# A change to a kernel

A Trainium2 kernel in Tile. Each change is traced through the code before it is run; then its result is given, and at the end why.

## The inputs

From the reference program:

~~~python
kernel_name = 'mk_xattn_seq_d2_seqx_r4_93c8c7'
~~~

The reference program's inputs, by name, type and shape:

~~~text
x: float32 [4, 512, 320]
ctx_768: float32 [4, 1601, 192]
L0_xattn_n1_g: float32 [320]
L0_xattn_n1_b: float32 [320]
L0_xattn_q1: float32 [320, 320]
L0_xattn_k1: float32 [320, 320]
L0_xattn_v1: float32 [320, 320]
L0_xattn_o1_w: float32 [320, 320]
L0_xattn_o1_b: float32 [320]
L0_xattn_n2_g: float32 [320]
L0_xattn_n2_b: float32 [320]
L0_xattn_q2: float32 [320, 320]
L0_xattn_k2: float32 [192, 320]
L0_xattn_v2: float32 [192, 320]
L0_xattn_o2_w: float32 [320, 320]
L0_xattn_o2_b: float32 [320]
L0_xattn_n3_g: float32 [320]
L0_xattn_n3_b: float32 [320]
L0_xattn_ff_w1: float32 [320, 2560]
L0_xattn_ff_b1: float32 [2560]
L0_xattn_ff_w2: float32 [1280, 320]
L0_xattn_ff_b2: float32 [320]
L1_xattn_n1_g: float32 [320]
L1_xattn_n1_b: float32 [320]
L1_xattn_q1: float32 [320, 320]
L1_xattn_k1: float32 [320, 320]
L1_xattn_v1: float32 [320, 320]
L1_xattn_o1_w: float32 [320, 320]
L1_xattn_o1_b: float32 [320]
L1_xattn_n2_g: float32 [320]
L1_xattn_n2_b: float32 [320]
L1_xattn_q2: float32 [320, 320]
L1_xattn_k2: float32 [192, 320]
L1_xattn_v2: float32 [192, 320]
L1_xattn_o2_w: float32 [320, 320]
L1_xattn_o2_b: float32 [320]
L1_xattn_n3_g: float32 [320]
L1_xattn_n3_b: float32 [320]
L1_xattn_ff_w1: float32 [320, 2560]
L1_xattn_ff_b1: float32 [2560]
L1_xattn_ff_w2: float32 [1280, 320]
L1_xattn_ff_b2: float32 [320]
~~~

## The kernel

This version passes the check below. Parts that the changes do not touch are left out, as marked.

~~~python
from collections import deque
from contextlib import ExitStack
import concourse.bass as bass
import concourse.tile as tile
from concourse import mybir
from concourse.masks import make_identity
from concourse._compat import with_exitstack
F32 = mybir.dt.float32
F32R = mybir.dt.float32r
I32 = mybir.dt.int32
AF = mybir.ActivationFunctionType
ALU = mybir.AluOpType
AX = mybir.AxisListType
PSUM = bass.MemoryType.PSUM
B, N, D = 4, 512, 320
S2, CTX = 1601, 192
H, DH = 20, 16
FF = 4 * D
L = 2
EPS = 1e-5
P = 128
NQ = N // P
G, HG = 5, 4
GD = HG * DH
SLOT = 32
GT = GD // SLOT
VW = DH + 1
NC2 = (S2 + P - 1) // P
DK = [(0, 0, 112), (1, 112, 112), (2, 224, 96)]
CK = [(0, 0, 96), (1, 96, 96)]
KB = CTX // 32
QT = (NC2 - 1) * 32
TAIL = S2 - 4 * QT
PIECE = (QT + 32) // 4
NHC = FF // P
AHEAD = 8
PARTS = [(0, 2 * HG), (2 * HG, H)]
FK = [(0, 0, P), (1, P, P)]
REST = D - 2 * P
NAMES = (
# ... lines 41 to 43 left out
    def __init__(self):
        self.at = {"PE": 0.0, "ACT": 0.0, "DVE": 0.0}
        self.free = [i * 1e-6 for i in range(8)]
        self.ready = [0.0] * 8
        self.bank_of = {}
        self.tiles = {}
        self.mode = None
        self.opens = {}
    def first(self):
        i = min(range(8), key=lambda i: self.free[i])
        assert self.free[i] < 1e8, self.bank_of
        return i
    def give(self, i, t):
        self.bank_of = {n: k for n, k in self.bank_of.items() if k != i}
        self.bank_of[t.tensor.name] = i
        self.opens[i] = self.free[i]
        self.free[i] = 1e9
    def unread(self, t):
        b = self.bank_of[t.tensor.name]
        self.free[b] = self.ready[b]
    def see(self, r):
        i = r.ins
        kind = type(i).__name__
        banks = {self.bank_of.get(x.bass_ap.tensor.name) for x in list(i.ins) + list(i.outs) if hasattr(x, "bass_ap")}
        banks.discard(None)
        sizes = []
        for x in list(i.outs) + list(i.ins):
            if hasattr(x, "bass_ap"):
                n = 1
                for _, k in list(x.ap)[1:]:
                    n *= k
                sizes.append(n)
        if kind == "InstMatmult":
            (b,) = banks
            mode = tuple(i.tile_size or (P, P))
            if mode != self.mode:
                self.at["PE"] = max([self.at["PE"], *self.tiles.values()]) + 0.25
                self.tiles, self.mode = {}, mode
            pos = tuple(i.tile_position or (0, 0))
            self.at["PE"] = max(self.at["PE"], self.opens.get(b, 0.0) + 0.1)
            one = i.ins[0].dtype == F32R
            cost = max(sizes[0] * (1 if one else 4) / 2280, 0.06)
            self.tiles[pos] = max(self.tiles.get(pos, 0.0), self.at["PE"]) + cost
            self.ready[b] = self.tiles[pos]
            return r
        eng = "ACT" if "Activat" in str(i.engine) else "DVE"
        n = max(sizes)
        cost, more, late = (0.112 + n / 1400, 0.14, 0.1) if eng == "ACT" else (0.042 + n / 960, 0.12, 0.17)
        start = max([self.at[eng]] + [self.ready[b] + late for b in banks])
        self.at[eng] = start + cost
        for b in banks:
            self.free[b] = start + cost + more
        return r
def slices(n, k):
    out, at = [], 0
    for i in range(k):
        w = n // k + (i < n % k)
        out.append((at, w))
        at += w
    return out
@with_exitstack
def kernel_body(ctx: ExitStack, tc: tile.TileContext, x, context, ws, out):
    nc = tc.nc
    dma = nc.sync.dma_start
    const = ctx.enter_context(tc.tile_pool(name="const", bufs=1))
    wpool = ctx.enter_context(tc.tile_pool(name="weights", bufs=1))
    one = ctx.enter_context(tc.tile_pool(name="one", bufs=1))
    two = ctx.enter_context(tc.tile_pool(name="two", bufs=2))
    three = ctx.enter_context(tc.tile_pool(name="three", bufs=3))
    dram = ctx.enter_context(tc.tile_pool(name="dram", bufs=1, space=bass.MemoryType.DRAM))
    ps = ctx.enter_context(tc.tile_pool(name="ps", bufs=1, space=PSUM))
    pace_of = Pace()
    see = pace_of.see
    def bank(name, shape=(P, 512)):
        i = pace_of.first()
        t = ps.tile(list(shape), F32, tag=f"bank{i}", name=name)
        pace_of.give(i, t)
        return t
    ctx.enter_context(tc.manual_schedule())
    ident = const.tile([P, P], F32, name="ident")
    make_identity(nc, ident)
    columns_of = const.tile([P, NC2 * H * VW + SLOT - VW], F32, name="vals")
    nc.gpsimd.memset(columns_of, 1.0)
    vals = columns_of[:, : NC2 * H * VW].rearrange("p (c h w) -> p c h w", h=H, w=VW)
    nmax = [const.tile([P, HG * NQ], F32, name=f"nmax{i}") for i in range(2)]
    kbuf = [const.tile([P, 4 * QT + P], F32, name=f"kT{i}") for i in range(4)]
    qbuf = [const.tile([P, 2, 2, N // 2], F32, name=f"q{i}") for i in range(4)]
    mrows = [const.tile([P, N], F32, name=f"m{i}") for i in range(2)]
    for m in mrows:
        nc.gpsimd.memset(m, 0.0)
    units_of = const.tile([P, P], F32, name="units")
    nc.gpsimd.memset(units_of, 1.0)
    fill = qbuf[3][:, 0].rearrange("p e n -> p (e n)")
    see(nc.vector.memset(fill, 1.0))
    xs = [const.tile([P, NQ, D], F32, name=f"x{b}") for b in range(B)]
    loaded = {}
    def load_x(b):
        src = x[b].rearrange("(c p) d -> p c d", p=P)
        def part(t):
            dma(out=xs[b][:, t], in_=src[:, t])
            loaded[b] = clock["round"] if t == NQ - 1 else 1 << 30
        return [lambda t=t: part(t) for t in range(NQ)]
    wself = wpool.tile([P, 9 * D], F32, name="wself")
    wq1, wk1, wv1 = (wself[:, i * 3 * D : (i + 1) * 3 * D].rearrange("p (k d) -> p k d", d=D) for i in range(3))
    wo = wpool.tile([P, 3, D], F32, name="wo")
    w1 = wpool.tile([P, 2, 2 * FF], F32, name="w1")
# ... lines 150 to 154 left out
    w1r = wpool.tile([P, FF], F32, name="w1r")
    w2 = wpool.tile([P, NHC, D], F32, name="w2")
# ... lines 157 to 164 left out
    own = const.tile([P, 7, N], F32, name="pr")
# ... lines 166 to 171 left out
    def place():
        these = places[at_place["kind"]]
        at_place["i"] = (at_place["i"] + 1) % len(these)
        return these[at_place["i"]]
    b1 = wpool.tile([P, 2 * NHC], F32, name="b1")
    brow = [wpool.tile([P, D], F32, name=f"brow{i}") for i in range(2)]
    lng = [wpool.tile([P, 3], F32, name=f"lng{i}") for i in range(3)]
    lnb = [wpool.tile([P, 3], F32, name=f"lnb{i}") for i in range(3)]
    loads = deque()
    def now(fs):
        for f in fs:
            f()
    def load_rows(t, w, chunks):
        return [lambda k=k, at=at, n=n: dma(out=t[:n, k, :], in_=w[at : at + n, :]) for k, at, n in chunks]
    def load_columns(t, v, chunks):
        with nc.allow_non_contiguous_dma(reason="a vector's elements go to partitions"):
            for k, at, n in chunks:
                dma(out=t[:n, k : k + 1], in_=v[at : at + n].rearrange("(p o) -> p o", o=1))
    def load_row(t, v):
        dma(out=t, in_=v.rearrange("(o d) -> o d", o=1).to_broadcast([P, D]))
    def load_bias(l, i):
        if i > 2:
            l, i = l + 1, i - 3
        if l < L:
            load_row(brow[(3 * l + i) % 2], ws[l][("o1_b", "o2_b", "ff_b2")[i]])
    def load_norm(l, i):
        for t, v in ((lng[i], ws[l][f"n{i + 1}_g"]), (lnb[i], ws[l][f"n{i + 1}_b"])):
            load_columns(t, v, FK if i == 2 else DK)
            if i == 2:
                for half in range(2):
                    load_columns(t[half * REST :], v, [(2, 2 * P, REST)])
    def load_self(l):
        return [lambda: load_norm(l, 0)] + [
            f for t, n in ((wq1, "q1"), (wk1, "k1"), (wv1, "v1")) for f in load_rows(t, ws[l][n], DK)
        ]
    def load_out(l, name):
        return load_rows(wo, ws[l][name], DK)
    def load_cross(l):
        def quarter(t, n, i):
            dma(out=t[i * 32 : (i + 1) * 32], in_=ws[l][n].rearrange("(k p) d -> p k d", p=32))
        return (
            [lambda: load_norm(l, 1)]
            + load_rows(wq2, ws[l]["q2"], DK)
            + load_rows(wv2, ws[l]["v2"], CK)
            + [lambda t=t, n=n, i=i: quarter(t, n, i) for t, n in ((wk_q, "k2"), (wv_q, "v2")) for i in range(4)]
        )
    def load_ff(l):
        def small():
            load_norm(l, 2)
            with nc.allow_non_contiguous_dma(reason="a vector's elements go to partitions"):
                dma(out=b1, in_=ws[l]["ff_b1"].rearrange("(c p) -> p c", p=P))
        return [small]
    def load_first(l):
        def last_rows(half):
            dma(
                out=w1r[half * REST : (half + 1) * REST, :],
                in_=ws[l]["ff_w1"][2 * P :, half * FF : (half + 1) * FF],
            )
        n = 2 * FF // 5
        second = ws[l]["ff_w2"].rearrange("(c p) f -> p c f", p=P)
        return (
            [
                lambda k=k, at=at, c=c: dma(out=w1[:, k, c : c + n], in_=ws[l]["ff_w1"][at : at + P, c : c + n])
                for k, at, _ in FK
                for c in range(0, 2 * FF, n)
            ]
            + [lambda half=half: last_rows(half) for half in range(2)]
            + [lambda c=c: dma(out=w2[:, c : c + 2], in_=second[:, c : c + 2]) for c in range(0, NHC, 2)]
        )
    class Unit:
        def __init__(self, l, kind, b, g):
            self.l, self.kind, self.b, self.g = l, kind, b, g
            self.cross = kind == "cross"
            self.nkeys = S2 if self.cross else N
            self.nch = (self.nkeys + P - 1) // P
            self.cols = [c * P for c in range(self.nch)]
            if self.cross:
                self.cols = [c % 4 * QT + c // 4 * P for c in range(self.nch - 1)] + [4 * QT]
            self.keyed = False
            self.slots = []
            self.kwhen = self.qwhen = None
            self.vmade = [0, 0]
            self.made = {"q": 0, "k": 0, "kv": 0}
            self.scored = 0
            self.valued = 0
            self.steps = 2 * self.nch if kind != "ff" else 2 * NHC + NQ
            self.before = self.other = None
            self.early = False
            self.own = {}
            self.pairs = self.hT = self.q = self.kvT = None
    units = []
    for l in range(L):
        for kind in ("self", "cross"):
            for b in range(B):
                for g in range(G):
                    units.append(Unit(l, kind, b, g))
        for b in range(B):
            units.append(Unit(l, "ff", b, 0))
    at = 0
    for i, u in enumerate(units):
        u.i = i
        u.start = at
        at += u.steps
    attn = [u for u in units if u.kind != "ff"]
    for i, u in enumerate(attn):
        u.n = i
        u.before = attn[i - 1] if i else None
        u.m = (i % (2 * B * G)) % (B * G)
        u.early = u.cross and u.m == 0
        if u.cross:
            u.kT, u.k0 = kbuf[(1, 2, 0, 3)[u.m % 4]], 0
            u.other = attn[i - (6 if u.m == 1 else 3 if u.m == 2 else 4)] if u.m else None
        else:
            part = u.m % 4 if u.m < B * G - 1 else 0
            u.kT, u.k0 = (kbuf[0], part * N) if part < 3 else (kbuf[2], 0)
            u.other = attn[i - 3] if u.m == B * G - 1 else attn[i - 4] if u.m > 3 or u.m == 3 and u.l else None
        u.qbuf = qbuf[i % 4]
        u.mrow = mrows[i % 2]
    chains = {n: deque() for n in ("divide", "project", "slots", "norm", "context", "early", "proj", "values")}
    clock = {"round": 0, "credit": 0.0, "lights": 0, "slots": 0, "tiles": None}
    ALIKE = ("project", "early", "proj", "values")
    LIGHT = 0.01
    stage = [0] * B
    start = {"on": True}
    def step_bank(shape, name):
        return bank(name, shape)
    def warm(n):
        ps = step_bank([P, 512], "wps")
        for _ in range(n):
            see(nc.tensor.matmul(ps[:, : 4 * P], lhsT=ident, rhs=fill, start=True, stop=True))
        pace_of.unread(ps)
    def yes():
        return True
    def add(chain, cost, f, due, ready=yes, soon=yes):
        chains[chain].append((cost if isinstance(cost, tuple) else (cost,), due, ready, soon, f))
    def late_by(n):
        if clock["tiles"] is None or sum(chains[n][0][0]) < 0.1:
            return 0
        return 0 if (n in ALIKE) == clock["tiles"] else 3
    def pick():
        heads = [
            (q[0][1] + late_by(n), n)
            for n, q in chains.items()
            if q and q[0][2]() and q[0][3]() and (q[0][0][0] != LIGHT or clock["lights"])
        ]
        return min(heads)[1] if heads else None
    def run(chain):
        costs, _, ready, _, f = chains[chain].popleft()
        assert ready(), chain
        f()
        clock["credit"] -= sum(costs)
    def pace():
        todo = []
        for q in chains.values():
            due = 1 << 30
            for costs, d, *_ in reversed(q):
                due = min(due, d)
                todo.append((due, sum(costs)))
        most = total = 0.0
        for due, cost in sorted(todo):
            total += cost
            most = max(most, total / max(1, due - clock["round"]))
        return most
    def next_cost():
        name = pick()
        return None if name is None else sum(chains[name][0][0])
    def tick():
        clock["round"] += 1
        clock["credit"] = max(-2.0, min(4.0, clock["credit"] + pace()))
    def steps(beside, lights=1):
        tick()
        clock["lights"], clock["slots"] = lights, 4
        clock["tiles"] = True if beside is None else None
        done = 0
        while True:
            name = pick()
            if name is None:
                break
            cost = sum(chains[name][0][0])
            if cost >= 0.1:
                share = (2.2, 1.1) if beside else (9.0, 9.0) if beside is False else (0.5, 0.75, 1.5)
                least = cost * share[done] if done < len(share) else 3.0
                if clock["credit"] < (3.0 if beside is False else least):
                    break
                done += 1
                if clock["tiles"] is not None:
                    clock["tiles"] = name in ALIKE
            run(name)
            if cost == LIGHT:
                clock["lights"] -= 1
            clock["slots"] -= name == "slots"
        clock["tiles"] = None
    def until(test, name):
        while not test():
            assert chains[name], name
            run(name)
    def guess_root(var):
        a, h, y, z = (two.tile([P, NQ], F32, tag=f"root{i}", name=f"root{i}") for i in range(4))
        see(nc.vector.tensor_scalar(a, var, EPS, None, ALU.add))
        see(nc.vector.tensor_scalar(
            z.bitcast(I32), a.bitcast(I32), 1, None, ALU.logical_shift_right
        ))
        see(nc.vector.tensor_scalar(y.bitcast(I32), z.bitcast(I32), -1, 0x5F3759DF, ALU.mult, ALU.add))
        eng = nc.vector if start["on"] else nc.gpsimd
        eng.tensor_scalar(h, a, -0.5, None, ALU.mult)
        return h, y, z
    def better_root(h, y, z):
        eng = nc.vector if start["on"] else nc.gpsimd
        eng.tensor_tensor(z, y, y, ALU.mult)
        eng.tensor_tensor(z, z, h, ALU.mult)
        eng.tensor_scalar(z, z, 1.5, None, ALU.add)
        eng.tensor_tensor(y, y, z, ALU.mult)
    hn_used = []
    readers = []
    def may_overwrite():
        return len(readers) < 2 or readers[-2]()
    def add_norm(l, b, i, put, done, due):
        xb = xs[b]
        s = {}
        def stats(t):
            if t == 0:
                hn_used.append(b)
                s["mv"] = two.tile([P, NQ, 2], F32, tag="mv", name="mv")
            st = three.tile([P, 6], F32, tag="st6", name="st6")
            see(nc.vector.bn_stats(st, xb[:, t, :]))
            see(nc.vector.bn_aggr(s["mv"][:, t, :], st))
        def root(step):
            if step == 0:
                s["root"] = guess_root(s["mv"][:, :, 1])
                s["rstd"] = s["root"][1]
            for _ in range(step + 1):
                better_root(*s["root"])
            s["round"] = clock["round"]
        def normalise(t):
            if t == 0:
                s["hn"] = one.tile([P, NQ, D + REST], F32, tag="hn", name="hn")
            for to, at, n in ((0, 0, D), (D, D - REST, REST))[: 1 + i // 2]:
                see(nc.vector.tensor_scalar(
                    s["hn"][:, t, to : to + n], xb[:, t, at : at + n],
                    s["mv"][:, t, 0:1], s["rstd"][:, t : t + 1], ALU.subtract, ALU.mult,
                ))
            s["round"] = clock["round"]
        def turn(k, at, n):
            if k == 0:
                s["hT"] = two.tile([P, 3, N], F32, tag="hT", name="hT")
                readers.append(done)
            ps = step_bank([P, N], "hps")
            n += REST if n == REST else 0
            for t in range(NQ):
                see(nc.tensor.transpose(ps[:n, t * P : (t + 1) * P], s["hn"][:, t, at : at + n], ident))
            if start["on"] and k == 1:
                see(nc.vector.tensor_scalar(
                    s["hT"][:n, k, :], ps[:n, :],
                    lng[i][:n, k : k + 1], lnb[i][:n, k : k + 1], ALU.mult, ALU.add,
                ))
            else:
                see(nc.scalar.activation(
                    s["hT"][:n, k, :], ps[:n, :], AF.Identity,
                    bias=lnb[i][:n, k : k + 1], scale=lng[i][:n, k : k + 1],
                ))
            for t in ((0,), (1,), (2, 3))[k]:
                nc.gpsimd.tensor_tensor(xb[:, t, :], xb[:, t, :], brow[(3 * l + i) % 2], ALU.add)
            if k == 2:
                hn_used.pop()
                put(s["hT"])
        for t in range(NQ):
            add(
                "norm", LIGHT, lambda t=t: stats(t), due - 22 + t,
                (lambda: stage[b] == 3 * l + i and not hn_used and b in loaded) if t == 0 else yes,
                (lambda: b == 0 or clock["round"] >= loaded[b] + 5) if t == 0 else yes,
            )
        for step in range(2):
            add(
                "norm", 0.0 if step else LIGHT, lambda step=step: root(step), due - 18 + step, yes,
                (lambda: clock["round"] > s["round"]) if step else yes,
            )
        for t in range(NQ):
            add(
                "norm", LIGHT, lambda t=t: normalise(t), due - 13 + t, yes,
                (lambda: clock["round"] >= s["round"] + 1) if t == 0 else yes,
            )
        for k, at, n in (DK if i < 2 else FK + [(2, 2 * P, REST)]):
            add(
                "norm", 0.58, lambda k=k, at=at, n=n: turn(k, at, n), due - 6 + 2 * k,
                may_overwrite if k == 0 else yes, lambda: clock["round"] >= s["round"] + 1,
            )
    CGRP = [(c0, min(2, NC2 - c0)) for c0 in range(0, NC2, 2)]
    ctx_in = {}
    def load_context(b, i):
        c0, n = CGRP[i]
        t = ctx_room[i % 2]
        rows = min(S2, (c0 + n) * P) - c0 * P
        full = rows // P
        if full:
            dma(
                out=t[:, :full, :],
                in_=context[b, c0 * P : (c0 + full) * P, :].rearrange("(c p) d -> p c d", p=P),
            )
        if rows % P:
            see(nc.vector.memset(t[rows % P // SLOT * SLOT :, full, :], 0.0))
            dma(out=t[: rows % P, full, :], in_=context[b, (c0 + full) * P : S2, :])
        ctx_in[b, i] = t, clock["round"]
    saved = [dram.tile([P, KB, QT + 32], F32, name=f"ctxT{b}") for b in range(B)]
    saved_tail = [dram.tile([CK[0][2], 2, TAIL], F32, name=f"tail{b}") for b in range(B)]
    def add_context(l, b, put, due, free):
        s = {}
        def tiles():
            s["cT"] = one.tile([P, KB, QT + 32], F32, tag="ctxT", name="ctxT")
            s["tail"] = one.tile([CK[0][2], 2, TAIL], F32, tag="tail", name="tail")
        def later(n):
            return lambda: clock["round"] >= s["round"] + n
        def load(k):
            if k == 0:
                tiles()
                dma(out=s["tail"], in_=saved_tail[b])
            dma(out=s["cT"][:, k : k + 2, :], in_=saved[b][:, k : k + 2, :])
            s["round"] = clock["round"]
        def save(k):
            dma(out=saved[b][:, k, :], in_=s["cT"][:, k, :])
            s["round"] = clock["round"]
        if l:
            for k in range(0, KB, 2):
                add("context", 0.0, lambda k=k: load(k), due - 14 + k, free if k == 0 else yes, later(2) if k else yes)
            add("context", 0.0, lambda: put(s), due - 2, yes, later(4))
            return
        def turn(i):
            if i == 0:
                tiles()
            c0, n = CGRP[i]
            t, _ = ctx_in.pop((b, i))
            for c in range(n):
                at = (c0 + c) * 32
                see(nc.vector.transpose(s["cT"][:, :, at : at + 32], t[:, c, :]))
            if i + 2 < len(CGRP):
                load_context(b, i + 2)
            if i + 1 == len(CGRP):
                s["last"] = t
        def tail():
            ps = step_bank([P, 2, P], "cps")
            for k, at, w in CK:
                see(nc.tensor.transpose(ps[:w, k, :TAIL], s["last"][:TAIL, 0, at : at + w], ident[:TAIL, :TAIL]))
            w = CK[0][2]
            see(nc.scalar.copy(s["tail"], ps[:w, :, :TAIL]))
            s["round"] = clock["round"]
            put(s)
        for i in range(len(CGRP)):
            add(
                "context", LIGHT, lambda i=i: turn(i), due - 2 * (len(CGRP) - i), free if i == 0 else yes,
                lambda i=i: clock["round"] >= ctx_in[b, i][1] + 4,
            )
        add("context", 0.3, tail, due)
        add("context", 0.0, lambda: dma(out=saved_tail[b], in_=s["tail"]), due, yes, later(2))
        for k in range(KB):
            add("context", 0.0, lambda k=k: save(k), due, yes, later(2))
    def lead(u):
        if u.i == 0:
            return 0
        return units[u.i - (AHEAD - 1 if u.early else 2 if u.m == 0 else 1)].start
    def tiles_of(n):
        return [(f, min(SLOT, n - f)) for f in range(0, n, SLOT)]
    held = {"open": 0}
    def split(x, high):
        eng = nc.vector if start["on"] else nc.gpsimd
        eng.tensor_scalar(high.bitcast(F32R), x, 1.0, None, ALU.mult)
        eng.tensor_tensor(x, x, high, ALU.subtract)
    def rows_of(t, s):
        return t.rearrange("(r s) n -> s r n", s=2)[s]
    groups = {"stage": deque(), "kstage": deque()}
    def empty(kind, left):
        while len(groups[kind]) > left:
            g = groups[kind].popleft()
            while g:
                g.popleft()()
    def stages(kind="stage"):
        empty(kind, 1)
        if kind == "kstage":
            kstage.reverse()
            return kstage[0]
        t = two.tile([P, 2, N // 2], F32, tag="stage", name="stage")
        return [t[:, e] for e in range(2)] + [t]
    def slots_soon(us, fs, name, kind="stage"):
        fs = list(fs)
        done = fs.pop()
        def last():
            done()
            for u in us:
                setattr(u, name, -9 if start["on"] else clock["round"])
        group = deque(fs + [last])
        groups[kind].append(group)
        for u in us:
            u.slots.append(group)
        if start["on"]:
            empty(kind, 0)
        for _ in tuple(group):
            add("slots", 0.0, lambda: group and group.popleft()(), clock["round"] + 3, yes, ready_at(clock["round"] + 2))
    def ready_at(r):
        return lambda: clock["slots"] > 0 and clock["round"] >= r
    def add_proj(u):
        wq, wk = wq2 if u.cross else wq1, wk1
        chain = "early" if u.early else "proj"
        due = lead(u) - (6 if u.cross else 10)
        keys_due, apart = (
            (units[u.i - 4].start, 8) if u.early else (lead(u) - 5, 3) if u.m == 1 else (due - 10, 4)
        ) if u.cross else (due, 0)
        tiles = [
            (
                i,
                slice((i * GT + f) * SLOT, (i * GT + f + 1) * SLOT),
                slice(u.g * GD + f * SLOT, u.g * GD + (f + 1) * SLOT),
            )
            for i in range(2)
# ... lines 583 to 585 left out
        if u.g == 0:
            last = units[u.before.i - u.before.g] if u.before else None
            def free():
                return last is None or last.made["kv" if last.cross else "k"] == G and last.vmade[1] == last.nch
            if u.cross and not u.early:
                add_context(u.l, u.b, lambda s: u.own.update(kv=s["cT"], tail=s["tail"]), keys_due - 3 * apart - 2, free)
            def hold_context():
                until(lambda: "kv" in u.own, "context")
                u.kvT = u.own["kv"]
            def hold():
                until(lambda: "h" in u.own, "norm")
                u.hT = u.own["h"]
                if not u.cross:
                    u.kvT = u.own["h"]
            if u.cross:
                add(chain, 0.0, hold_context, keys_due - 3 * apart - 2, yes, lambda: "kv" in u.own)
            else:
                add(chain, 0.0, hold, due - 4, yes, lambda: "h" in u.own)
        parts = 2 if u.cross else 1
        made = {}
        def queries(part):
            w = N // 2 // parts
            at = [i * (N // 2) + part * w for i in range(2)]
            ps = step_bank([P, 512], "qps")
            for k, _, n in DK:
                for i, to, gs in tiles:
                    see(nc.tensor.matmul(
# ... lines 613 to 621 left out
            cols = slice(part * w, (part + 1) * w)
            see(nc.scalar.mul(low[:, cols], ps[:, :w], DH**-0.5))
            split(low[:, cols], high[:, cols])
            if part < parts - 1:
                return
            def move(s, i):
                queue = (nc.sync, nc.scalar)[s] if start["on"] else nc.sync
                queue.dma_start(
                    out=rows_of(u.qbuf[:, i].rearrange("p e n -> p (e n)"), s),
                    in_=both[i * GD : (i + 1) * GD].rearrange("p e n -> p (e n)"),
                )
# ... lines 633 to 635 left out
        def keys():
            ps = step_bank([P, 512], "kps")
            w = N // 2
            for k, _, n in DK:
                for i, to, gs in tiles:
                    see(nc.tensor.matmul(
# ... lines 642 to 650 left out
            def move(e, i):
                queue = (nc.sync, nc.scalar)[i] if start["on"] else nc.sync
                queue.dma_start(
                    out=rows_of(u.kT[:, u.k0 + i * w : u.k0 + (i + 1) * w], e),
                    in_=(high, low)[e][i * GD : (i + 1) * GD, :],
                )
# ... lines 657 to 666 left out
        def keys_of_context(i):
# ... lines 668 to 684 left out
            def move(e, v, at, where, tail):
                to = rows_of(v.kT, e)
                part = (high, low)[e][where : where + GD]
                if tail:
                    dma(out=to[:, 4 * QT :].rearrange("d (a w) -> d a w", a=4), in_=part[:, :, QT - at :])
                    return
                full = to[:, : 4 * QT].rearrange("d (a w) -> d a w", a=4)
                w = min(PIECE, QT - at)
                dma(out=full[:, :, at : at + w], in_=part[:, :, :w])
            fs = [
                lambda e=e, piece=piece, tail=tail: move(e, *piece, tail)
                for piece in pieces[i] for e in range(2) for tail in range(1 + (piece[1] + PIECE > QT))
            ]
            last = i + 1 == len(pieces)
            if last:
                fs.append(lambda: first.made.update(kv=first.made["kv"] + len(mates)))
                for v in mates:
                    v.keyed = True
            slots_soon(mates, fs, "kwhen" if last else "kpart", "kstage")
        def unread():
            return u.n < 4 or attn[u.n - 4].scored == attn[u.n - 4].nch
        def free():
            return all(v.other is None or v.other.scored == v.other.nch for v in mates or [u])
        def add_queries():
            if u.g == 0 and u.cross:
                add(chain, 0.0, hold, due - 4, yes, lambda: "h" in u.own)
            for part in range(parts):
                add(chain, (0.05 + 0.427 / parts,) * 3, lambda part=part: queries(part), units[u.i - 2].start if u.early else due - 2, unread)
        if not u.cross:
            if u.i:
# ... lines 715 to 718 left out
        else:
            for i in range(len(pieces) if mates else 0):
                after = (3 - i) * apart if len(pieces) == 4 else (1 - i) * 2 * apart
                add(chain, 1.1, lambda i=i: keys_of_context(i), keys_due - after, free)
            add_queries()
    def add_values(u):
        tail_k = CK if u.cross else DK
        wv = wv2 if u.cross else wv1
        def values(i, c):
            h0, h1 = PARTS[i]
            w = (h1 - h0) * DH
            ps = step_bank([P, 512], "vps")
            r = TAIL if u.cross else P
            source = u.own["tail"] if u.cross else u.kvT
            at = 0 if u.cross else c * P
            for k, _, n in tail_k:
                for f, m in tiles_of(r):
                    see(nc.tensor.matmul(
                        ps[f : f + m, :w],
                        lhsT=source[:n, k, at + f : at + f + m],
                        rhs=wv[:n, k, h0 * DH : h1 * DH],
                        start=(k == 0),
                        stop=(k == len(tail_k) - 1),
                    ))
            see(nc.scalar.copy(vals[:r, c, h0:h1, 0:DH], ps[:r, :w].rearrange("p (h d) -> p h d", d=DH)))
            u.vmade[i] += 1
        def values_of_context(i, s):
            h0, h1 = PARTS[i]
            w = (h1 - h0) * DH
            pss = [bank("vps") for _ in range(4)]
            for k in range(KB):
                for a, ps in enumerate(pss):
                    rows = slice(a * SLOT, (a + 1) * SLOT)
                    see(nc.tensor.matmul(
                        ps[:, :w],
                        lhsT=u.kvT[rows, k, s * P : (s + 1) * P],
                        rhs=wv_q[rows, k, h0 * DH : h1 * DH],
                        start=(k == 0),
                        stop=(k == KB - 1),
                    ))
            for a, ps in enumerate(pss):
                see((nc.vector.tensor_copy if a % 2 else nc.scalar.copy)(
                    vals[:, 4 * s + a, h0:h1, 0:DH], ps[:, :w].rearrange("p (h d) -> p h d", d=DH)
                ))
            u.vmade[i] += 4
        for i, g in enumerate((0, 2)):
            user = attn[u.n - (4, 1)[i]] if u.n else None
            w = (PARTS[i][1] - PARTS[i][0]) * DH
            def free(c, user=user):
                return u.kvT is not None and (user is None or user.valued > min(c, user.nch - 1))
            for s in range((NC2 - 1) // 4 if u.cross else 0):
                add(
                    "values", 0.2 + w / 100, lambda i=i, s=s: values_of_context(i, s),
                    units[u.i + g].start + (4 * s - 12 if i else 8 * s), lambda s=s, free=free: free(4 * s + 3),
                )
            for c in (NC2 - 1,) if u.cross else range(u.nch):
                add(
                    "values", 0.15 + w / 600 * len(tail_k), lambda i=i, c=c: values(i, c),
                    units[u.i + g].start + 2 * c, lambda c=c, free=free: free(c),
                )
    def max_pairs(u):
# ... lines 780 to 783 left out
        u.pm = two.tile([P, NQ, HG, ns], F32, tag="pm", name="pm") if ns > 1 else None
        def passes(heads, outs, t, keys):
            def one_pass(e):
                for j, out in zip(heads, outs):
                    rows = slice(j * SLOT, (j + 1) * SLOT)
                    see(nc.tensor.matmul(
                        out,
                        lhsT=u.q[rows, t // 2, e, t % 2 * P : (t % 2 + 1) * P].bitcast(F32R),
                        rhs=u.kT[rows, keys].bitcast(F32R),
                        start=(e == 0),
                        stop=(e == 1),
                    ))
            return [lambda e=e: one_pass(e) for e in range(2)]
        def full_two(heads, t, s):
            pss = [bank("sps") for _ in heads]
            if ns == 1:
                to = u.nm.rearrange("p (j t) -> p j t", t=NQ)[:, :, t]
            else:
                to = u.pm[:, t, :, s]
            def reduce():
                for j, ps in zip(heads, pss):
                    see(nc.vector.tensor_reduce(to[:, j : j + 1], ps, AX.X, ALU.max, negate=(ns == 1)))
            keys = slice(u.k0 + s * 512, u.k0 + (s + 1) * 512)
            return passes(heads, pss, t, keys), reduce
        def rest_two(heads):
            w = rest + rest % 2
            pss = [bank("sps") for _ in heads]
            todo = [
                f
                for t in range(NQ)
                for f in passes(
                    heads, [ps[:, t * w : (t + 1) * w] for ps in pss], t, slice(u.nkeys - w, u.nkeys),
                )
            ]
            def reduce():
                for j, ps in zip(heads, pss):
                    see(nc.vector.tensor_reduce(
                        u.pm[:, :, j, full], ps[:, : NQ * w].rearrange("p (t w) -> p t w", w=w), AX.X, ALU.max
                    ))
            return todo, reduce
        pairs = [
            deque([lambda heads=heads, t=t, s=s: full_two(heads, t, s)] for s in range(full) for t in range(NQ))
            for heads in ((2, 3), (0, 1))
        ]
        if rest:
            for q, heads in zip(pairs, ((2, 3), (0, 1))):
                q.append([lambda heads=heads: rest_two(heads)])
        return pairs
    def max_reduce(u):
        if u.pm is not None:
            see(nc.vector.tensor_reduce(
                u.nm.rearrange("p (j t) -> p t j", t=NQ), u.pm, AX.X, ALU.max, negate=True
            ))
    def max_end(u):
        both = two.tile([P, SLOT], F32, tag="nm2", name="nm2")
        turned = two.tile([P, SLOT], F32, tag="turned", name="turned")
        high, low = (both.rearrange("p (j e t) -> p e j t", j=HG, e=2)[:, e] for e in range(2))
        nm = u.nm.rearrange("p (j t) -> p j t", t=NQ)
        see(nc.vector.tensor_scalar(high.bitcast(F32R), nm, 1.0, None, ALU.mult))
        see(nc.vector.tensor_tensor(low, nm, high, ALU.subtract))
        see(nc.vector.transpose(turned, both))
        to = u.mrow.rearrange("(n s) (t i r) -> s i n t r", s=DH, t=NQ, r=SLOT)[0]
        for i in range(P // SLOT):
            queue = (nc.sync, nc.scalar)[i % 2] if start["on"] else nc.sync
            queue.dma_start(out=to[i], in_=turned[i * SLOT : (i + 1) * SLOT, :])
    def add_finish(u):
        when = [clock["round"]]
        def since(i, n):
            return lambda: len(when) > i and clock["round"] >= when[i] + n
        turned = one.tile([P, N // SLOT, SLOT], F32, tag="oturn", name="oturn")
        def sums():
            see(nc.vector.transpose(turned.rearrange("p b s -> p (b s)"), u.o))
            u.rd = two.tile([P, N // SLOT], F32, tag="rd", name="rd")
            see(nc.vector.reciprocal(u.rd, turned[:, :, DH]))
            when.append(clock["round"])
        def divide():
            see(nc.vector.tensor_tensor(
                turned[:, :, :DH], turned[:, :, :DH],
                u.rd.rearrange("p (b o) -> p b o", o=1).to_broadcast([P, N // SLOT, DH]), ALU.mult,
            ))
            see(nc.vector.transpose(u.o, turned.rearrange("p b s -> p (b s)")))
            when.append(clock["round"])
        def turn():
            if u.g == 0:
                held["outT"] = two.tile([P, 3, N], F32, tag="aT", name="aT")
            for j in range(HG):
                f = u.g * GD + j * DH
                k = next(k for k, at, n in DK if at <= f < at + n)
                row = f - DK[k][1]
                dma(out=held["outT"][row : row + DH, k, :], in_=u.o[j * SLOT : j * SLOT + DH, :])
            if u.g == G - 1:
                end(held["outT"])
        def project(aT, t, part):
            cols = slice(part * D // 2, (part + 1) * D // 2)
            ps = step_bank([P, 512], "ops")
            for k, at, n in DK:
                for f, m in tiles_of(P):
                    see(nc.tensor.matmul(
                        ps[f : f + m, : D // 2],
                        lhsT=aT[:n, k, t * P + f : t * P + f + m],
                        rhs=wo[:n, k, cols],
                        start=(k == 0),
                        stop=(k == 2),
                    ))
            see(nc.vector.tensor_tensor(xs[u.b][:, t, cols], ps[:, : D // 2], xs[u.b][:, t, cols], ALU.add))
        def end(aT):
            now = clock["round"]
            held["open"] += 1
            for t in range(NQ):
                for part in range(2):
                    add(
                        "project", (0.317,) * 3, lambda t=t, part=part: project(aT, t, part),
                        now + 6 + u.nch * t + u.nch // 2 * part, yes, lambda: clock["round"] >= now + 3,
                    )
            add("project", 0.0, done, now + 6 + u.nch * NQ)
        def done():
            held["open"] -= 1
            after(u)
        r = when[0]
        add("divide", LIGHT, sums, r - 20, yes, since(0, 3))
        add("divide", LIGHT, divide, r - 20, yes, since(1, 1))
        add("divide", 0.0, turn, r - 20, lambda: u.g or held["open"] < 2, since(2, 1))
    late = []
    def flush():
        for f in late:
            f()
        late.clear()
    def round_of(scores, maxima):
        todo = [f() for f in scores] + [f() for f in maxima]
        for i in range(max((len(passes) for passes, _ in todo), default=0)):
            for passes, _ in todo:
                if i < len(passes):
                    passes[i]()
        for _, then in todo:
            then()
    def main(u, give, nxt):
        pr = {}
        if at_place["kind"] != u.kind:
            at_place.update(kind=u.kind, i=min(at_place["i"], len(mine) - 1))
        def score(c, j):
            r = min(P, u.nkeys - c * P)
            rows = slice(j * SLOT, (j + 1) * SLOT)
            st = bank("st")
            keys = u.kT[rows, u.k0 + u.cols[c] : u.k0 + u.cols[c] + r].bitcast(F32R)
            def product(e):
                see(nc.tensor.matmul(st[:r, :], lhsT=keys, rhs=u.q[rows, :, e].bitcast(F32R), start=(e == 0), stop=False))
            def less_maximum():
                see(nc.tensor.matmul(
                    st[:r, :],
                    lhsT=units_of[rows, :r].bitcast(F32R),
                    rhs=u.mrow[rows, :].bitcast(F32R),
                    start=False,
                    stop=True,
                ))
            def exponential():
                p = place()
                see(nc.scalar.activation(p[:r], st[:r], AF.Exp))
                pr[c, j] = p
            return [lambda: product(0), lambda: product(1), less_maximum], exponential
        last = nxt is None or nxt.kind == "ff"
        def values(c):
            if u.g in (0, 2):
                until(lambda: units[u.i - u.g].vmade[u.g // 2] > c, "values")
            ps = bank("av")
            r = min(P, u.nkeys - c * P)
            for j in range(HG):
                head = (c * H + u.g * HG + j) * VW
                see(nc.tensor.matmul(
                    ps[j * SLOT : (j + 1) * SLOT, :],
                    lhsT=columns_of[:r, head : head + SLOT],
                    rhs=pr.pop((c, j))[:r, :],
                    start=True,
# ... lines 956 to 958 left out
            if c == 0:
                u.o = three.tile([P, N], F32, tag="o", name="o")
# ... lines 961 to 963 left out
            else:
                vo = place()
                see(nc.scalar.copy(vo, ps))
                nc.gpsimd.tensor_tensor(u.o, u.o, vo, ALU.add)
            if u.valued == u.nch:
                add_finish(u)
        for c in range(u.nch):
            extra = []
            if last:
                round_of([lambda j=j: score(c, j) for j in range(HG)], [])
                tick()
            else:
# ... lines 976 to 984 left out
            flush()
            late.append(lambda c=c: values(c))
            steps(None, 1 if extra or c == u.nch - 1 else 2)
            for i, e in enumerate(extra[1:]):
                if i and next_cost() is not None:
# ... lines 990 to 996 left out
    ff_read = []
    norms = deque(u for u in units if u.g == 0)
    def add_norms(i):
        while norms and norms[0].i <= i + (1 if norms[0].kind == "ff" else AHEAD + 1 if norms[0].early else 6):
            u = norms.popleft()
            if u.kind == "ff":
                add_norm(u.l, u.b, 2, lambda t, u=u: setattr(u, "hT", t), lambda u=u: u in ff_read, u.start - 4)
            else:
                def done(u=u):
                    return u.made["q"] == G and (u.cross or u.made["k"] == G and u.vmade[1] == u.nch)
                due = lead(u) - 10
                add_norm(u.l, u.b, int(u.cross), lambda t, u=u: u.own.update(h=t), done, due)
    def ff_main(u, give, nxt):
        done = 0
        def beside(room, n):
            nonlocal done
            if room:
                for extra in give(done, True)[1]:
                    round_of([], extra)
            done += n
            if done == u.steps - 1 and nxt is not None and nxt.kind != "ff":
                max_reduce(nxt)
                max_end(nxt)
            steps(True)
            for _ in range(n - 1):
                steps(False)
        hc = one.tile([P, 5, N], F32, tag="ctxT", name="hid")
        hid = [hc[:, i, :] for i in range(5)]
        def full(c, pss, ahead):
            for i, ps in enumerate(pss):
                for k, at, n in FK:
                    see(nc.tensor.matmul(
                        ps,
                        lhsT=w1[:, k, i * FF + c * P : i * FF + (c + 1) * P],
                        rhs=u.hT[:, k, :],
                        start=ahead and k == 0,
                        stop=not ahead and k == 1,
                    ))
        def rests(c, pss, ahead):
            for e in range(2):
                for i, ps in enumerate(pss[e]):
                    rows = slice(i * REST, (i + 1) * REST)
                    see(nc.tensor.matmul(
                        ps,
                        lhsT=w1r[rows, (c + e) * P : (c + e + 1) * P],
                        rhs=u.hT[rows, 2, :],
                        start=ahead,
                        stop=not ahead,
                    ))
        def gate(c, pss):
            gl = mine[5 + c % 2]
            see(nc.scalar.activation(gl, pss[1], AF.Gelu, bias=b1[:, NHC + c : NHC + c + 1]))
            if c >= len(hid):
                hid.append(mine[c - 5])
            see(nc.vector.scalar_tensor_tensor(hid[c], pss[0], b1[:, c : c + 1], gl, ALU.add, ALU.mult))
        def banks():
            return [[bank("fps"), bank("fps")] for e in range(2)]
        pss = None
        for c in range(0, NHC, 2):
# ... lines 1056 to 1059 left out
            for e in range(2):
                if e or ahead:
                    beside(ahead and not e, 2)
                full(c + e, pss[e], not ahead)
# ... lines 1064 to 1087 left out
    EARLY = 7
    def before(u):
        if u.kind == "cross" and u.g == 1 and u.b + 1 < B or u.kind == "self" and u.m == EARLY - 2:
            b = u.b + 1 if u.cross else 0
            if u.l == 0:
                load_context(b, 0)
                load_context(b, 1)
        if u.kind == "ff" and u.b == 0 and u.l + 1 < L:
            loads.extend(load_self(u.l + 1))
        if u.kind == "cross" and u.m == B * G - 1:
            loads.extend(load_first(u.l))
        if u.kind == "self" and u.m == EARLY:
            add_context(u.l, 0, lambda s: units[u.i - u.m + B * G].own.update(kv=s["cT"], tail=s["tail"]), u.start + 36, yes)
    def after(u):
        stage[u.b] += 1
        if u.b == B - 1:
            load_bias(u.l, ("self", "cross", "ff").index(u.kind) + 2)
            if u.kind == "self":
                loads.extend(load_out(u.l, "o2_w"))
            if u.kind == "cross" and u.l + 1 < L:
                loads.extend(load_out(u.l + 1, "o1_w"))
            if u.l + 1 < L:
                if u.kind == "ff":
                    loads.extend(load_cross(u.l + 1))
                    loads.extend(load_ff(u.l + 1))
    def left(v):
        return sum(map(len, v.pairs))
    def at_hand(v):
        return not (v.qwhen is None or v.kwhen is None) and clock["round"] >= max(v.qwhen, v.kwhen) + 3
    def at_once(v):
        chain = "early" if v.early else "proj"
        until(lambda: v.q is not None and v.keyed, chain)
        for group in v.slots:
            while group:
                group.popleft()()
# ... lines 1123 to 1134 left out
        def give(h, alone=False):
# ... lines 1136 to 1219 left out
_INS = ["x", "ctx_768"] + [f"L{l}_xattn_{n}" for l in range(L) for n in NAMES]
def kernel(**inputs):
# ... lines 1222 to 1228 left out
    for name in _INS:
        a = _np.ascontiguousarray(inputs[name])
        arrays[f"in_{name}_dram"] = a
        args[name] = nc.dram_tensor(
            f"in_{name}_dram", a.shape, _mybir.dt.from_np(a.dtype), kind="ExternalInput"
        ).ap()
    y = nc.dram_tensor("out_0_dram", (B, N, D), F32, kind="ExternalOutput").ap()
# ... lines 1236 to 1241 left out
~~~

## The check

Each version is built for the chip and then run in the instruction-level simulator with its race detector on. The run must end, and the outputs must be finite and agree with the reference within bounds. A version can fail by a data race, a semaphore race, a deadlock, NaN or inf, wrong values, a read of memory that it has not written, or a refusal by the build. The simulator fills memory that was never written with NaN and refuses most reads of bytes that still belong to an earlier tile. Tile gives a tile its slot at its first write; tiles of one tag take their slots in the order in which the code first writes them, while other ready work may be reordered; a deadlock over slots is found when the kernel is built. The race detector takes semaphore waits and drains, with what follows from them, as order. Queue order serves between TensorE's matmuls and transposes, except in the row-tile case below; on another engine it does not order a compute instruction's write after an earlier compute instruction's read, whatever the distance. It also counts as data races, when nothing orders them, two engines on one PSUM bank and 32-partition quadrant, reads included; two matmuls from different row tiles of one tiling mode into one bank and quadrant; and two Pool instructions in which different Q7 cores both read or both write the same 16 partitions, the cores being counted from each operand's start partition. A wait on an engine's compute instruction covers its earlier compute instructions. Most reads of SBUF or PSUM bytes last written under another tensor's name are refused, padding included.

## Change 1, to the kernel above

~~~diff
--- before.py
+++ after.py
@@ -473,6 +473,7 @@
         ctx_in[b, i] = t, clock["round"]
     saved = [dram.tile([P, KB, QT + 32], F32, name=f"ctxT{b}") for b in range(B)]
     saved_tail = [dram.tile([CK[0][2], 2, TAIL], F32, name=f"tail{b}") for b in range(B)]
+    sums_of, one_over = ([dram.tile([H, N], F32, name=f"{n}{b}") for b in range(B)] for n in ("sums", "over"))
     def add_context(l, b, put, due, free):
         s = {}
         def tiles():
@@ -847,22 +848,7 @@
             queue = (nc.sync, nc.scalar)[i % 2] if start["on"] else nc.sync
             queue.dma_start(out=to[i], in_=turned[i * SLOT : (i + 1) * SLOT, :])
     def add_finish(u):
-        when = [clock["round"]]
-        def since(i, n):
-            return lambda: len(when) > i and clock["round"] >= when[i] + n
-        turned = one.tile([P, N // SLOT, SLOT], F32, tag="oturn", name="oturn")
-        def sums():
-            see(nc.vector.transpose(turned.rearrange("p b s -> p (b s)"), u.o))
-            u.rd = two.tile([P, N // SLOT], F32, tag="rd", name="rd")
-            see(nc.vector.reciprocal(u.rd, turned[:, :, DH]))
-            when.append(clock["round"])
-        def divide():
-            see(nc.vector.tensor_tensor(
-                turned[:, :, :DH], turned[:, :, :DH],
-                u.rd.rearrange("p (b o) -> p b o", o=1).to_broadcast([P, N // SLOT, DH]), ALU.mult,
-            ))
-            see(nc.vector.transpose(u.o, turned.rearrange("p b s -> p (b s)")))
-            when.append(clock["round"])
+        now = clock["round"]
         def turn():
             if u.g == 0:
                 held["outT"] = two.tile([P, 3, N], F32, tag="aT", name="aT")
@@ -871,8 +857,40 @@
                 k = next(k for k, at, n in DK if at <= f < at + n)
                 row = f - DK[k][1]
                 dma(out=held["outT"][row : row + DH, k, :], in_=u.o[j * SLOT : j * SLOT + DH, :])
+            dma(
+                out=sums_of[u.b][u.g * HG : (u.g + 1) * HG],
+                in_=u.o.rearrange("(j s) n -> s j n", s=SLOT)[DH],
+            )
             if u.g == G - 1:
-                end(held["outT"])
+                held["open"] += 1
+                divide(held["outT"])
+        def divide(aT):
+            s = {"round": clock["round"]}
+            room = one.tile([P, N], F32, tag="oturn", name="oturn")
+            w = H * N // P
+            every = sums_of[u.b].rearrange("h n -> (h n)").rearrange("(p w) -> p w", w=w)
+            each = one_over[u.b].rearrange("h n -> (h n)").rearrange("(p w) -> p w", w=w)
+            def then(n, f, cost=0.0):
+                def g():
+                    f()
+                    s["round"] = clock["round"]
+                add("divide", cost, g, now - 20, yes, lambda: clock["round"] >= s["round"] + n)
+            def times(k, n):
+                nc.gpsimd.tensor_tensor(aT[:n, k, :], aT[:n, k, :], room[:n], ALU.mult)
+            def spread(k, at, n):
+                dma(
+                    out=room[:n],
+                    in_=one_over[u.b][at // DH : (at + n) // DH].rearrange("h (o n) -> h o n", o=1).to_broadcast(
+                        [n // DH, DH, N]
+                    ),
+                )
+            then(3, lambda: dma(out=room[:, :w], in_=every))
+            then(3, lambda: see(nc.vector.reciprocal(room[:, :w], room[:, :w])), LIGHT)
+            then(1, lambda: dma(out=each, in_=room[:, :w]))
+            for k, at, n in DK:
+                then(3, lambda k=k, at=at, n=n: spread(k, at, n))
+                then(2, lambda k=k, n=n: times(k, n))
+            then(1, lambda: end(aT))
         def project(aT, t, part):
             cols = slice(part * D // 2, (part + 1) * D // 2)
             ps = step_bank([P, 512], "ops")
@@ -888,7 +906,6 @@
             see(nc.vector.tensor_tensor(xs[u.b][:, t, cols], ps[:, : D // 2], xs[u.b][:, t, cols], ALU.add))
         def end(aT):
             now = clock["round"]
-            held["open"] += 1
             for t in range(NQ):
                 for part in range(2):
                     add(
@@ -899,10 +916,7 @@
         def done():
             held["open"] -= 1
             after(u)
-        r = when[0]
-        add("divide", LIGHT, sums, r - 20, yes, since(0, 3))
-        add("divide", LIGHT, divide, r - 20, yes, since(1, 1))
-        add("divide", 0.0, turn, r - 20, lambda: u.g or held["open"] < 2, since(2, 1))
+        add("divide", 0.0, turn, now - 20, lambda: u.g or held["open"] < 2, lambda: clock["round"] >= now + 3)
     late = []
     def flush():
         for f in late:
~~~

### Trace

1. The hunks, in order.
   - Near `saved_tail`: eight DRAM tiles `sums0..3` and `over0..3`, each [20, 512] F32, in pool `dram`.
   - `add_finish` head: the per-unit DVE work goes (`sums`, `divide`, tag `rd`, the old `oturn` tile).
   - `turn`: one more DMA, row 16 of each 32-row slot of `u.o` into `sums_of[u.b]`. At g = 4, `held["open"] += 1` and `divide(aT)`.
   - New `divide`: `room` [128, 512] (tag `oturn`), a DRAM round trip, three `spread` DMAs, three Pool multiplies, then `end`.
   - `end` no longer increments `open`. The tail adds one "divide" item, `turn`, with a soon test of `now + 3`.

2. DRAM tiles. The eight names differ, as `ctxT{b}` and `tail{b}` do. Rows u.g*4..u.g*4+3 are written by g = 0..4, so all 20 rows exist before `every` is read, since that read is emitted after the g = 4 `turn`. Tile orders the write, the read and the next sublayer's overwrite, as for `saved`.

3. The new row read. `u.o.rearrange("(j s) n -> s j n", s=SLOT)[DH]` gives partitions 16, 48, 80, 112, shape [4, 512], with partitions in dim 0 alone. Row 16 is the product with the ones column of `vals`, the same sum that `turned[:, :, DH]` gave. It is written under the name of `u.o`.

4. Shapes in `divide`. w = 20*512/128 = 80, so `every` and `each` are [128, 80] over 10240 elements, which closes. `spread` reads heads at//16 to (at+n)//16: 0-7, 7-14, 14-20, which matches row f - at in `outT`. For the first two chunks its destination is [112, 512] and its source [7, 16, 512]. Could the unequal rank be refused? `max_end` already moves `turned` rows [32, 32] into `to[i]` of shape [8, 4, 32]. Partitions stay in dim 0 of `room[:n]`; the step of 0 is on the DRAM source, and the Trainium skill lets a DMA source repeat.

5. Pool multiplies. `times` has both inputs and output in SBUF, all starting at partition 0. Each Q7 core keeps its own 16 partitions, so no two cores share them. No PSUM operand appears. `room[:n]` is fully written by `spread` before it is read.

6. `room` reuse. The reciprocal in place, `each` reading `[:, :80]` and `spread` overwriting are RAW and WAR on one tile, ordered by Tile. The slot is 2 KiB, as before; `rd` disappears. Space falls.

7. Removed order. The old `turn` read `u.o` after an in-place divide; now it reads raw sums of products, and `aT` is scaled before `end` adds `project`. Values are algebraically the same, with no division by an unwritten row.

8. `held["open"]`. The old code raised it inside `turn` at g = 4 through `end`; the new code raises it in the same call. At a g = 0 turn, `open < 2` still protects the two `aT` slots. It now stays raised about 23 rounds longer.

9. Does the longer chain delay later turns? All the `then` items are appended to `chains["divide"]` in one call, and `pick` looks only at `q[0]`. Any later unit's `turn` therefore waits behind the whole block. Minimum gaps are 3, 3, 1, (3, 2) three times, and 1: 23 rounds. Let R be the round of `add_finish` for the g = 4 unit n. Its turn runs at R+3 at the earliest: load at R+6, reciprocal R+9, `each` R+10, `spread` R+13, `times` R+15, `spread` R+18, `times` R+20, `spread` R+23, `times` R+25, `end` R+26. `turn` of unit n+1 cannot run before R+26. In the old code the minimum gaps before a unit's turn added up to only 5 rounds after its finish.

10. What does that hold? `u.o = three.tile(..., tag="o")` has three slots, and `turn` is the last reader. In self attention nch = 4 and `steps = 2 * nch` = 8. `values(c)` is flushed one c late, so unit n finishes in n+1's first c. First writes of o follow at R+2 (n+1), R+10 (n+2), R+18 (n+3) and R+26 (n+4). o(n+3) takes the slot of o(n), free since R+3. o(n+4) needs the slot of o(n+1), whose reader is the turn due at R+26 at the earliest. In cross attention a unit lasts 26 rounds, so there is room.

11. So the margin in self attention is zero rounds. It holds only if every round runs the chains and a unit really takes eight rounds. Printed lines: `steps` runs the chains, while `tick` alone advances the clock, as in the `last` branch. The loop `for i, e in enumerate(extra[1:]):` tests `if i and next_cost() is not None:`, so its first trip does not take that arm; the remainder is left out. If chains run only once per c, at odd offsets, the gaps round up: load R+7, reciprocal R+11, `each` R+13, `spread` R+17, `times` R+19, `spread` R+23, `times` R+25, `spread` R+29. Then o(n+4) is written in the code before `turn` of n+1 is emitted.

12. Would that order be fatal? The first write of o(n+4) waits for the release of o(n+1), which needs the `turn` DMA of n+1. That DMA stands on the sync queue behind the last `spread`, which needs `times` of chunk 1 to have read `room`. Where that `times` is issued after the Pool add `u.o, u.o, vo` of n+4, it stands behind an instruction that needs o(n+4). Even without that, the slot request precedes the only instruction that frees the slot. This is a cycle over slots, found at the build. Nothing in `main`'s printed lines makes it wait for the "divide" chain before taking a new o.

13. Other consequences of lateness. In cross attention of b = 3, `project` dues run from about R+32 to R+77, while ff of b = 3 starts near R+72. Its overdue norm items raise `pace`, so the projects are pulled forward; the `ready` assertion in `run` is a lesser risk. `wo` reloads follow `done` and still have over 50 rounds.

14. Weighing. Data, shapes, engines and DRAM order close. The riskiest point is tag `o`: a FIFO of 23 rounds in front of the turns, against three slots and eight-round units, leaves no spare round. A chain run skipped where an item is due, or any shorter unit, makes the slot request come before the read that frees it. The deciding loop body is partly unseen, so a pass stays possible; the forecast is a slot deadlock found when the kernel is built, first in self attention of layer 0.

Verdict before the run: it deadlocks (chance of passing: 36 in 100).

### Result

The version deadlocked.

~~~text
DeadlockException: Deadlock detected!
Tile o_2816 (needed by I-2817, InstTensorCopy from kernel.py::975) is waiting for a slot of tag 'o' (without tag= or offset=, a tile's tag is its name) of pool 'three' (bufs=3); all of that tag's slots are held by o_1965, o_2240, o_2515.
Tile sps_2874 (needed by I-2878, InstMatmult from kernel.py::790) is waiting for a slot of tag 'bank7' of pool 'ps' (bufs=1); all of that tag's slots are held by av_2811.
If the tiles on a line above must be live at the same time, raise bufs= for their tag or give some of them another tag.
  line 1251, in kernel: with _tile.TileContext(nc) as tc:
~~~

## Trying a fix

Steps 9 to 12 found this. `o_2816` asks for a slot of `three`'s three, all held, while a turn that would free one waits behind `then` items in the FIFO "divide"; `sps_2874` only follows through `av_2811`. Turns need their own chain, and project dues must not slip.

~~~diff
--- before.py
+++ after.py
@@ -288,5 +288,5 @@
         u.qbuf = qbuf[i % 4]
         u.mrow = mrows[i % 2]
-    chains = {n: deque() for n in ("divide", "project", "slots", "norm", "context", "early", "proj", "values")}
+    chains = {n: deque() for n in ("divide", "over", "project", "slots", "norm", "context", "early", "proj", "values")}
     clock = {"round": 0, "credit": 0.0, "lights": 0, "slots": 0, "tiles": None}
     ALIKE = ("project", "early", "proj", "values")
@@ -875,5 +875,5 @@
                     f()
                     s["round"] = clock["round"]
-                add("divide", cost, g, now - 20, yes, lambda: clock["round"] >= s["round"] + n)
+                add("over", cost, g, now - 20, yes, lambda: clock["round"] >= s["round"] + n)
             def times(k, n):
                 nc.gpsimd.tensor_tensor(aT[:n, k, :], aT[:n, k, :], room[:n], ALU.mult)
@@ -906,5 +906,4 @@
             see(nc.vector.tensor_tensor(xs[u.b][:, t, cols], ps[:, : D // 2], xs[u.b][:, t, cols], ALU.add))
         def end(aT):
-            now = clock["round"]
             for t in range(NQ):
                 for part in range(2):
~~~

With "over" apart, a turn can run three rounds after its finish, before three later units ask for `o`. Blocks of one sublayer stay in order in "over", so `room` keeps one user. Project dues now count from the finish, which keeps `done` early for `open < 2` and for the norm's `stage` test. The risks are left-out code that lists the chains, and the never-run DRAM round trip with its broadcast. A pass is likelier than not. Chance of passing: 72 in 100.

The patched version passed the check.

The run confirms that with "over" apart each `turn` frees its slot in time; the patched version was not run on a chip. The patch cures the fault, adds no order and keeps the batched division. The third hunk was not tested alone: no run shows that "project dues must not slip", since the message names only tags 'o' and 'bank7'. With the minimum gaps of step 9, in self attention all eight project items are now due before `end` adds them, and in cross attention four of the eight, which gives up part of their spacing by due round. The test `clock["round"] >= now + 3` on these items also holds from the start, so they no longer wait three rounds after `end`. No other printed place needs mending.

## Why change 1 failed

The deciding rule is that a tag has `bufs` slots and a slot is released only after the last access to its tile; it comes from `bufs=3`, the message and the way Tile releases a tile. Before the change only `sums` and `divide` of its own unit stood before a `turn` in "divide", so the row DMAs read `u.o` a few rounds after the finish, well before a third later unit asked for a slot.

On a chip. The build stops while the instructions are being ordered, so no program exists and nothing reaches a chip.

The trace in hindsight. Steps 9, 10 and 12 decided it. Recounted, the offsets R+6 to R+26 and the `o` writes at R+2, R+10, R+18 and R+26 hold. Step 12 goes too far where it says "Even without that": a slot request that comes before the freeing read in the code is not yet a cycle, since other engines go on past it. The DMAs of that `turn` must also be held behind work that waits for the new `o`. The message names no path for that. Step 11 rested partly on left-out lines of `main`, so the exact round in which the margin is lost is not shown. The `ready` assertion that step 13 feared did not fail in the patched version, but that version also moves the project dues earlier, so its run does not test that worry for the change's own dues.

To carry over. When a change adds several delayed items to a first-in-first-out work list that also holds the last reader of a rotating tile, add up their minimum delays and compare the sum with the rounds until that tag's slots run out.
